# A change to a kernel

A Trainium2 kernel in raw Bass. Each change is traced through the code before it is run; then its result is given, and at the end why.

## The inputs

The reference program's inputs, by name, type and shape:

~~~text
x: float32 [4, 256, 256]
ctx_512: float32 [4, 256, 64]
g_xattn: float32 [1]
g_ffn: float32 [1]
L0_xattn_W0: float32 [8, 64, 32]
L0_xattn_a_self0: float32 [8, 32]
L0_xattn_a_neigh0: float32 [8, 32]
L0_xattn_b0: float32 [8, 32]
L0_xattn_W1: float32 [8, 256, 32]
L0_xattn_a_self1: float32 [8, 32]
L0_xattn_a_neigh1: float32 [8, 32]
L0_xattn_b1: float32 [8, 32]
L0_ffn_w_router: float32 [8, 256]
L0_ffn_wg: float32 [8, 640, 256]
L0_ffn_wu: float32 [8, 640, 256]
L0_ffn_wd: float32 [8, 256, 640]
L0_ffn_sg: float32 [2, 640, 256]
L0_ffn_su: float32 [2, 640, 256]
L0_ffn_sd: float32 [2, 256, 640]
~~~

## The kernel

This version passes the check below. Parts that the changes do not touch are left out, as marked.

~~~python
import itertools
from contextlib import ExitStack
import concourse.bass as bass
from concourse import mybir
F32 = mybir.dt.float32
BF16 = mybir.dt.bfloat16
U32 = mybir.dt.uint32
I32 = mybir.dt.int32
ALU = mybir.AluOpType
ACT = mybir.ActivationFunctionType
AX = mybir.AxisListType
P = 128
B, N, D = 4, 256, 256
F_IN = 64
HEADS, FO = 8, 32
E, NSH, I = 8, 2, 640
T = B * N
HV = N // P
TT = T // P
KC = D // P
IC = I // P
TOPK = 2
SLOT_TILES = TOPK * TT + E - 1
REGION = T + P
REGIONS = E + 1
ROW = D + 8
W_COL, ID_COL = D, D + 1
QUAD = 4
UNITS = HV * HEADS // QUAD
LAYERS = 2
LEAK = 0.2
MASK = 1e10
EPS = 1e-5
BIG = 3.0e38
GU = 2 * I
W_GU, W_DOWN = KC * GU, IC * D
W_EXP = W_GU + W_DOWN
# ... lines 38 to 47 stand in the diff
RING = 3
WEIGHTS_AHEAD = 2
PEELED = 4
ROUTED_LOOPS = (SLOT_TILES - WEIGHTS_AHEAD - PEELED) // SLOTS_IN
N_PARAMS = 2 * LAYERS * D + 2
QUADS = HEADS // QUAD
ORDER = ((0, 0), (1, 0), (2, 0), (0, 1), (3, 0), (1, 1), (2, 1), (3, 1))
STREAM = len(ORDER)
ALL_UNITS = STREAM * UNITS
# ... lines 57 to 64 stand in the diff
    return UNITS * (ORDER.index((n, 1)) + 1) + steps
TURN_X_NORM = {step_after(n, UNITS): n for n in range(PAIR)}
COPY_X_NORM = {step_after(n, UNITS + 1): n for n in range(PAIR)}
CHOOSE = {step_after(n, UNITS + 2 + k): (n, k) for n in range(PAIR) for k in range(2)}
# ... lines 69 to 74 stand in the diff
    if w < FIRST_FILL:
        return ()
    if w < SECOND_FILL:
        first = 2 * (w - FIRST_FILL) - 1
        return tuple((0, s) if 0 <= s < PIECES + len(DOWNS) else None for s in (first, first + 1))
    first = 2 * (w - SECOND_FILL) - 1
# ... lines 81 to 91 stand in the diff
        def bank(name, shape, dt=F32):
            return stack.enter_context(nc.psum_tensor(name, shape, dt))[(slice(None),) * len(shape)]
        def sem(name):
            return stack.enter_context(nc.semaphore(name))
# ... lines 96 to 106 left out
        gate_tanh = sb("gate_tanh", [P, 3, N])
        gate_silu = sb("gate_silu", [P, 3, N])
        y_sb = sb("y_sb", [P, HV, D])
# ... lines 110 to 117 stand in the diff
            for s in shape[1:]:
                n *= s
            n = n if dt == F32 else (n + 1) // 2
            a = scratch_at[0]
            scratch_at[0] = a + n
            assert scratch_at[0] <= E * W_EXP
            v = weights[:, a:a + n]
            if dt != F32:
                v = v.bitcast(dt)
            if len(shape) == 3:
                v = v.rearrange("p (a b) -> p a b", a=shape[1])
            return v
        x_in = [carve([P, HV, D]) if n < PAIR else sb(f"x_in{n}", [P, HV, D]) for n in range(B)]
        spare_in = tile_in.rearrange("p s r -> p (s r)")
        spare_t = tile_t.rearrange("p s k n -> p (s k n)")
        mask = [carve([P, HV, D]) for n in range(PAIR)] + [
            spare_in[:, n * HV * D:(n + 1) * HV * D].rearrange("p (h d) -> p h d", h=HV) for n in range(B - PAIR)]
# ... lines 135 to 145 stand in the diff
        sums = carve([P, PAIR, HV * HEADS])
        o_inv = carve([P, HV * HEADS])
        invb = carve([P, QUADS, N])
# ... lines 149 to 156 left out
        wa_prod = [att_exp] + elu
        a_of = params_sb[:, 0:2 * LAYERS * D].rearrange("p (l s h f) -> p l s h f", l=LAYERS, s=SIDES, h=HEADS)
        gates = params_sb[:, 2 * LAYERS * D:2 * LAYERS * D + 2]
# ... lines 160 to 173 stand in the diff
        ld_ctx = [sem(f"ld_ctx{c}") for c in range(PAIR)]
        ld_shared = sem("ld_shared")
# ... lines 176 to 188 stand in the diff
        sums_inverted, invb_turned, invb_copied = sem("sums_inverted"), sem("invb_turned"), sem("invb_copied")
        h0_ready, h1_ready, h1_turned, h1_read = sem("h0_ready"), sem("h1_ready"), sem("h1_turned"), sem("h1_read")
        ld_bias, bias_ready = sem("ld_bias"), sem("bias_ready")
        x_norm_ready, x_norm_turned, x_norm_copied = sem("x_norm_ready"), sem("x_norm_turned"), sem("x_norm_copied")
        rows_copied, router_ready, router_exped = sem("rows_copied"), sem("router_ready"), sem("router_exped")
        both_ready, ranks_ready, ranks_read = sem("both_ready"), sem("ranks_ready"), sem("ranks_read")
        sent_ready, st_early_rows, st_late_rows = sem("sent_ready"), sem("st_early_rows"), sem("st_late_rows")
        gu_ready, tanh_ready, silu_ready, hid_ready = sem("gu_ready"), sem("tanh_ready"), sem("silu_ready"), sem("hid_ready")
        y_ready, y_saved, st_base = sem("y_ready"), sem("y_saved"), sem("st_base")
        fill_step, st_fill, table_ready = sem("fill_step"), sem("st_fill"), sem("table_ready")
        r_gu, r_tanh, r_silu, r_hid = sem("r_gu"), sem("r_tanh"), sem("r_silu"), sem("r_hid")
        r_y, r_ysb = sem("r_y"), sem("r_ysb")
        r_ld = [sem(f"r_ld{i}") for i in range(SLOTS_IN)]
# ... lines 202 to 209 left out
        before = sb("before", [P, HV * E])
        next_row = sb("next_row", [P, E])
        pos_f = sb("pos_f", [P, TOPK, HV])
        pos = sb("pos", [P, B, TOPK, HV], U32)
        token_id = sb("token_id", [P, HV])
# ... lines 215 to 219 left out
        expert_i = sb("expert_i", [P, SLOT_TILES], I32)
        row_i = sb("row_i", [P, SLOT_TILES], I32)
        ramp_pri = sb("ramp_pri", [P, E])
# ... lines 223 to 229 stand in the diff
        pad_row = sb("pad_row", [P, ROW])
        zero_row = sb("zero_row", [P, D])
        block = stack.enter_context(nc.Block())
        @block.sync
        def _(sp):
            def load_ctx(n):
                sp.dma_start(ctx_sb[n % PAIR][0:F_IN, :], ctx_t[n]).then_inc(ld_ctx[n % PAIR], 16)
            def load_x(n):
                sp.dma_start(x_in[n], x[n * N:(n + 1) * N, :].rearrange("(h p) d -> p h d", p=P)).then_inc(ld_x[n], 16)
            first = LAYERS * D
            sp.dma_start(params_sb[0:F_IN, 0:first],
                         params[0:first].rearrange("(o d) -> o d", o=1).to_broadcast([F_IN, first])).then_inc(ld_params0, 16)
# ... lines 242 to 245 left out
                [P, N_PARAMS - first])).then_inc(ld_params, 16)
            sp.dma_start(w1_sb, w1.rearrange("(k p) n -> p k n", p=P)).then_inc(ld_w1, 16)
            sp.dma_start(bias[:, 0, :], bias_t).then_inc(ld_bias, 16)
# ... lines 249 to 265 stand in the diff
            sp.wait_ge(x_norm_ready, HV * B)
            sp.wait_ge(y_saved, PAIR)
            sp.wait_ge(st_early_rows, 16 * TOPK * HV * PAIR)
# ... lines 269 to 274 stand in the diff
            FULL = SLOT_TILES // SLOTS_IN - 1
            with sp.Fori(1, 1 + FULL) as q:
                for s in range(SLOTS_IN):
                    j = SLOTS_IN * q + s
                    sp.wait_ge(r_add, 16 * (j - SLOTS_IN + 1))
                    load_tile(j, s)
            for j in range(SLOTS_IN * (1 + FULL), SLOT_TILES):
                sp.wait_ge(r_add, 16 * (j - SLOTS_IN + 1))
                load_tile(j, j % SLOTS_IN)
            sp.wait_ge(r_add, 16 * SLOT_TILES)
# ... lines 285 to 311 stand in the diff
            pool.memset(pad_row, 0.0).then_inc(fill_step, 1)
            pool.wait_ge(fill_step, 2)
            pool.iota(pad_row[:, ID_COL:ID_COL + 1].bitcast(I32), pattern=[[0, 1]], base=T,
                      channel_multiplier=1).then_inc(fill_step, 1)
            for n in range(B):
                for k in range(TOPK):
                    pool.memset(rows[n][k][:, :, ID_COL + 1:ROW], 0.0).then_inc(ramp_ready, 1)
# ... lines 319 to 334 left out
            def make_mask(n, c):
                pool.wait_ge(inv_ready, n + 1)
                for half in range(HV):
                    pool.tensor_scalar(mask[n][:, half, :], x_in[n][:, half, :], stats[c][:, half, 6:7], stats[c][:, half, 7:8],
                                       ALU.subtract, ALU.mult).then_inc(mask_step, 1)
                pool.wait_ge(mask_step, HV * (n + 1))
                pool.tensor_scalar(mask[n], mask[n], 1.0, MASK, ALU.subtract, ALU.mult).then_inc(mask_ready, 1)
            for n in range(B):
                power(n, n % PAIR)
                make_mask(n, n % PAIR)
                if n == 1:
                    pool.wait_ge(ld_w1, 16)
                    pool.wait_ge(ld_params, 16)
                    for k in range(KC):
                        pool.tensor_tensor(wa_prod[1 + k].rearrange("p a (h f) -> p a h f", f=FO),
                                           w1_sb[:, k, :].rearrange("p (s h f) -> p s h f", s=1, h=HEADS).to_broadcast([P, SIDES, HEADS, FO]),
# ... lines 351 to 357 stand in the diff
                power(B + n, n % PAIR)
# ... lines 359 to 364 stand in the diff
                pool.sem_inc(pool_passed, 1)
                pool.indirect_dma_start(
                    out=out, out_offset=bass.IndirectOffsetOnAxis(ap=tile_in[:, slot, ID_COL:ID_COL + 1].bitcast(U32), axis=0),
                    in_=y_sb[:, y_slot, :], in_offset=None, compute_op=ALU.add).then_inc(r_add, 16)
# ... lines 369 to 375 left out
        def _(pe):
            def feature_sources(L):
                n, layer = ORDER[L]
                if layer == 0:
# ... lines 380 to 402 stand in the diff
                if L > 0:
                    pe.wait_ge(feat_copied, L)
                if L >= PAIR:
                    pe.wait_ge(invb_copied, L - 1)
                src = feature_sources(L)
                for half in range(HV):
                    for k, (v, w, wa) in enumerate(src):
# ... lines 410 to 434 stand in the diff
                mm.then_inc(probs_turned, 1)
            def weigh(w):
                L, u = w // UNITS, w % UNITS
                half, quad = u // 2, u % 2
                if u == 0:
                    pe.wait_ge(feat_copied, L + 1)
# ... lines 441 to 443 left out
                for m in range(HV):
                    for i in range(QUAD):
                        h = quad * QUAD + i
                        mm = pe.matmul(ps_o[i * FO:(i + 1) * FO, quad * N + half * P:quad * N + (half + 1) * P],
# ... lines 448 to 452 left out
            def turn_rows(src, done):
                for half in range(HV):
                    for k in range(KC):
                        mm = pe.transpose(ps_t[:, (k * HV + half) * P:(k * HV + half + 1) * P],
                                          src[:, half, k * P:(k + 1) * P], ident)
                mm.then_inc(done, 1)
            def spread_inverse(L):
# ... lines 460 to 463 left out
                for quad in range(QUADS):
                    for half in range(HV):
                        a = half * HEADS + quad * QUAD
                        v = inv_wide[:, a:a + QUAD, :].rearrange("p h f -> p (h f)")
                        mm = pe.transpose(ps_f[:, quad * N + half * P:quad * N + (half + 1) * P], v, ident)
                mm.then_inc(invb_turned, 1)
            def turn_h1(L):
                n = ORDER[L][0]
                pe.wait_ge(h1_ready, n + 1)
                for half in range(HV):
                    for quad in range(QUADS):
                        mm = pe.transpose(ps_t[:, half * D + quad * P:half * D + (quad + 1) * P],
# ... lines 476 to 480 left out
            def router(n, dst):
                pe.wait_ge(x_norm_copied, n + 1)
                for half in range(HV):
                    for k in range(KC):
                        mm = pe.matmul(dst[:, half * E:(half + 1) * E], x_norm_t[n % PAIR][:, k, half * P:(half + 1) * P],
# ... lines 486 to 495 left out
            def gate_up(n, i, dst):
                base = SHARED_AT + i // IC * W_GU
                for part, col in enumerate(gate_col(i % IC)):
                    for k in range(KC):
                        a = base + k * GU + col
                        mm = pe.matmul(dst[:, part * N:(part + 1) * N], weights[:, a:a + P],
                                       x_norm_t[n % PAIR][:, k, :], start=(k == 0), stop=(k == KC - 1))
                mm.then_inc(gu_ready, 1)
            def down(n, half, e, dst):
                for i in range(IC):
                    a = SHARED_DOWN_AT + e * W_DOWN + i * D
                    mm = pe.matmul(dst, hid_shared[:, e, i, half * P:(half + 1) * P], weights[:, a:a + D],
                                   start=(e == 0 and i == 0), stop=(e == NSH - 1 and i == IC - 1))
                if half == HV - 1 and e == NSH - 1:
                    mm.then_inc(y_ready, 1)
            def shared_piece(n, i):
                m = PIECES * (n - 1) + i
                if i == 0:
# ... lines 514 to 521 stand in the diff
            def filler(slot):
                n, piece = slot
                if n > 0:
                    shared_piece(n, piece)
                    return
                if piece == 0:
# ... lines 528 to 559 stand in the diff
                        pe.wait_ge(router_exped, 2)
# ... lines 561 to 585 stand in the diff
            def shared_down(n, e, half):
                pe.wait_ge(hid_ready, PIECES * n + IC * (e + 1))
                if e == 0 and half == 0:
                    pe.wait_ge(probs_copied, ALL_UNITS)
# ... lines 590 to 595 left out
            pe.wait_ge(invb_copied, STREAM)
# ... lines 597 to 623 left out
            def turn_in(q, r):
# ... lines 625 to 628 left out
                for k in range(KC):
                    mm = pe.transpose(ps_t[:, k * P:(k + 1) * P], tile_in[:, r % SLOTS_IN, k * P:(k + 1) * P], ident)
                mm.then_inc(r_xt, 1)
            def gate_chunk(q, r, c):
# ... lines 633 to 639 left out
                for i in range(cw // P):
                    for part, col in enumerate(gate_col(c0 // P + i)):
                        for k in range(KC):
                            a = k * GU + col
                            mm = pe.matmul(ps_chunk[c][:, part * cw + i * P:part * cw + (i + 1) * P], ring[r % RING][:, a:a + P],
# ... lines 645 to 649 left out
            def down_tile(q, r):
# ... lines 651 to 655 left out
                for i in range(IC):
                    mm = pe.matmul(ps_o[:, 0:D], hid_t[:, r % 2, i * P:(i + 1) * P],
# ... lines 658 to 678 left out
            pe.wait_ge(y_saved, B)
# ... lines 680 to 684 left out
            for s in range(PEELED + SLOTS_IN * ROUTED_LOOPS, SLOT_TILES + 1):
                step(0, s)
        @block.scalar
# ... lines 688 to 698 stand in the diff
                act.wait_ge(feat_ready, L + 1)
# ... lines 700 to 708 stand in the diff
                for i in range(QUAD):
                    v = logits[:, w % AHEAD, i * N:(i + 1) * N]
                    s = u * QUAD + i
                    ins = act.activation(v, v, ACT.Exp, bias=neg_max[:, w % AHEAD, i:i + 1], scale=-1.0,
                                         accum_out=sums[:, L % PAIR, s:s + 1])
                ins.then_inc(probs_ready, 1)
            def copy_turned(w):
                act.wait_ge(probs_turned, w + 1)
                act.activation(probs_t[:, w % 2, :], ps_pt, ACT.Copy).then_inc(probs_copied, 1)
# ... lines 718 to 722 left out
            def elu_exponent(L):
                act.wait_ge(o_read, L + 1)
                for quad in range(QUADS):
                    ins = act.activation(att_exp[:, quad, :], att[:, quad, :], ACT.Exp, bias=bias_col(0, ORDER[L][1], quad))
                ins.then_inc(exp_ready, 1)
            def copy_x_norm(n):
                act.wait_ge(x_norm_turned, n + 1)
                act.activation(x_norm_t[n % PAIR].rearrange("p k n -> p (k n)"), ps_t, ACT.Copy).then_inc(x_norm_copied, 1)
            def router_exponent(n, src):
# ... lines 732 to 734 left out
                act.activation(router_exp, src[:, 0:HV * E].rearrange("p (a e) -> p a e", a=HV), ACT.Exp, scale=-1.0).then_inc(router_exped, 1)
            def tanh_piece(n, i, s):
                act.wait_ge(gu_ready, PIECES * n + i + 1)
                act.activation(gate_tanh[:, s, :], ps_chunk[s][:, 0:N], ACT.Tanh, scale=0.5).then_inc(tanh_ready, 1)
# ... lines 739 to 755 stand in the diff
                    copy_x_norm(COPY_X_NORM[w])
                if u == 2 and 2 <= L + 1 < STREAM:
                    copy_features(L + 1)
                if w + 1 < ALL_UNITS:
                    exponent(w + 1)
                if slots_now and slots_now[0] and slots_now[0][1] < PIECES:
                    tanh_piece(*slots_now[0], piece_bank(*slots_now[0]))
# ... lines 763 to 768 stand in the diff
                    tanh_piece(*slots_now[1], piece_bank(*slots_now[1]))
                if w == SECOND_FILL:
# ... lines 771 to 826 left out
        def _(dve):
            count = [0]
            def link(ins):
                count[0] += 1
                ins.then_inc(dstep, 1)
# ... lines 832 to 846 stand in the diff
                project(0, F_IN, True)
            def project_second(k):
                dve.wait_ge(prod_ready, k)
                project(k, P, k == KC)
            def row_stats(src, c, nth):
                for half in range(HV):
                    dve.bn_stats(stats[c][:, half, 0:6], src[:, half, :]).then_inc(bn_ready, 1)
                dve.wait_ge(bn_ready, HV * (nth + 1))
                for half in range(HV):
                    ins = dve.bn_aggr(stats[c][:, half, 6:8], stats[c][:, half, 0:6])
                link(ins)
                dve.tensor_scalar(stats[c][:, :, 7:8], stats[c][:, :, 7:8], EPS, None, ALU.add).then_inc(var_ready, 1)
            def mask_stats(n):
                dve.wait_ge(ld_x[n], 16)
# ... lines 861 to 881 stand in the diff
                    ins = dve.tensor_tensor_reduce(v, v, mask[n][:, u // 2, :], -1.0, BIG, ALU.add, ALU.min,
                                                   neg_max[:, w % AHEAD, i:i + 1])
                ins.then_inc(max_ready, 1)
            def invert_sums(L):
                dve.wait_ge(probs_ready, UNITS * (L + 1))
# ... lines 887 to 889 left out
            def divide(L):
# ... lines 891 to 893 left out
                dve.tensor_tensor(att, ps_o.rearrange("p (a n) -> p a n", a=QUADS), invb, ALU.mult).then_inc(o_read, 1)
                dve.wait_ge(o_read, L + 1)
                for quad in range(QUADS):
                    ins = dve.tensor_scalar(elu[c][:, quad, :], att[:, quad, :], bias_col(1, ORDER[L][1], quad),
                                            bias_col(2, ORDER[L][1], quad), ALU.max, ALU.add)
                link(ins)
            def end_elu(L):
                n, layer = ORDER[L]
# ... lines 902 to 927 left out
            def save_base(n, src):
                dve.wait_ge(y_ready, n + 1)
                if n > 0:
                    dve.wait_ge(st_base, 16 * n)
                dve.scalar_tensor_tensor(out=y_sb, in0=src, scalar=tanh_gates[:, 1:2], in1=x_in[n],
                                         op0=ALU.mult, op1=ALU.add).then_inc(y_saved, 1)
# ... lines 934 to 954 left out
            def place(n, src):
# ... lines 956 to 960 left out
                dve.tensor_tensor(next_row, next_row, src[:, HV * E:(HV + 1) * E], ALU.add).then_inc(ranks_read, 1)
                dve.wait_ge(ranks_read, n + 1)
                dve.wait_ge(rows_copied, n + 1)
                for k in range(TOPK):
# ... lines 965 to 968 left out
                    link(dve.tensor_tensor(sel[:, k, :], sel[:, k, :], before, ALU.mult))
                    link(dve.tensor_reduce(pos_f[:, k, :], te(sel[:, k, :]), AX.X, ALU.add))
# ... lines 971 to 976 stand in the diff
                                       ramp_128.rearrange("p (o t) -> p o t", o=1).to_broadcast([P, E, TT]), ALU.is_gt))
                link(dve.tensor_reduce(tiles_r[:, 0, :], ev, AX.X, ALU.add))
# ... lines 979 to 993 left out
                dve.scalar_tensor_tensor(out=row_i, in0=expert_f, scalar=float(REGION), in1=start_r,
                                         op0=ALU.mult, op1=ALU.add).then_inc(table_ready, 1)
            def filled_piece(slot):
                if slot and slot[1] < PIECES:
                    shared_piece(*slot, piece_bank(*slot))
            def tail_piece(n, i):
# ... lines 1000 to 1016 stand in the diff
                    mask_max(w + 3)
                if slots_now:
# ... lines 1019 to 1041 left out
                    choose(*CHOOSE[w])
                if w == PLACE_FIRST:
                    place(0, ps_t)
# ... lines 1045 to 1051 stand in the diff
            place(1, ps_f)
            tail_piece(1, FILLED + 1)
            add_attention(3)
# ... lines 1055 to 1104 left out
def kernel(x, ctx_512, g_xattn, g_ffn, L0_xattn_W0, L0_xattn_a_self0, L0_xattn_a_neigh0, L0_xattn_b0,
# ... lines 1106 to 1135 left out
        "w_shared": np.concatenate([a for part in all_rows(L0_ffn_sg, L0_ffn_su, L0_ffn_sd) for a in part], -1),
    }
    arrays = {n: np.ascontiguousarray(a) for n, a in arrays.items()}
# ... lines 1139 to 1144 stand in the diff
    r = run_bass_kernel_spmd(nc, [arrays], core_ids=[0])
    return r.results[0]["out"][0:T].reshape(B, N, D)
~~~

## The check

Each version is built for the chip and then run in the instruction-level simulator with its race detector on. The run must end, and the outputs must be finite and agree with the reference within bounds. A version can fail by a data race, a semaphore race, a deadlock, NaN or inf, wrong values, a read of memory that it has not written, or a refusal by the build. The simulator fills memory that was never written with NaN and refuses most reads of bytes that still belong to an earlier tile.

## Change 1, to the kernel above

~~~diff
--- before.py
+++ after.py
@@ -38,10 +38,11 @@
 SHARED_AT = E * W_EXP
 SHARED_DOWN_AT = SHARED_AT + NSH * W_GU
 GATE_CHUNKS = ((0, 256), (256, 256), (512, 128))
-PARTS = 3
 SIDES = 2
-PART_ROWS = 32 * PARTS
-RAMPS = 16
+KINDS = 2
+T_ROWS = KINDS * HEADS
+T_AT, S_AT, WA_COLS = SIDES * HEADS, SIDES * HEADS + T_ROWS, SIDES * HEADS + T_ROWS + HEADS
+RAMPS = 17
 PIECES = NSH * IC
 DOWNS = ((0, 0), (0, 1), (1, 0), (1, 1))
 SLOTS_IN = 6
@@ -57,8 +58,6 @@
 LAST = STREAM - 1
 PAIR = 2
 AHEAD = 4
-def layers_before(L, layer):
-    return sum(1 for n, l in ORDER[:max(L, 0)] if l == layer)
 def second_layer(L):
     return 0 <= L < STREAM and ORDER[L][1] == 1
 def step_after(n, steps):
@@ -69,6 +68,14 @@
 PLACE_FIRST = step_after(0, 2 * UNITS + 1)
 def routers_before(w):
     return sum(1 for at in COPY_X_NORM if at < w)
+def layer_of(n, layer):
+    return ORDER.index((n, layer))
+def nodes_at(L):
+    ready = UNITS * (L - 2)
+    if ORDER[L][1] == 1:
+        ready = max(ready, UNITS * (layer_of(ORDER[L][0], 0) + 1) + 2)
+    return ready
+NODES_AT = {nodes_at(L): L for L in range(PAIR, STREAM)}
 FIRST_FILL = step_after(0, UNITS + 1)
 SECOND_FILL = step_after(1, UNITS + 1)
 def filler_slots(w):
@@ -81,11 +88,11 @@
     return tuple((1, s) if s >= 0 else None for s in (first, first + 1))
 FILLED = 2 * (ALL_UNITS - SECOND_FILL) - 1
 def piece_bank(n, i):
-    return (PIECES * (n - 1) + i) % 3 if n > 0 else 0
+    return (PIECES * (n - 1) + i) % 3 if n > 0 else i % 2
 def gate_col(i):
     c0, cw = GATE_CHUNKS[i * P // 256]
     return 2 * c0 + i * P - c0, 2 * c0 + cw + i * P - c0
-def build(nc, x, ctx_t, w0, w1, params, bias_t, w_router, w_routed, w_shared, slots, out):
+def build(nc, x, ctx_t, w0, w1, params, bias_t, w_router, w_routed, w_shared, t_rows, slots, out):
     with ExitStack() as stack:
         def sb(name, shape, dt=F32):
             return stack.enter_context(nc.sbuf_tensor(name, shape, dt))[(slice(None),) * len(shape)]
@@ -110,8 +117,8 @@
         tile_in = sb("tile_in", [P, SLOTS_IN, ROW])
         tile_t = sb("tile_t", [P, 2, KC, P])
         w1_sb = sb("w1_sb", [P, KC, D])
-        wa_sb = sb("wa_sb", [P, 1 + KC, PART_ROWS])
-        LATE = 5
+        wa_sb = sb("wa_sb", [P, 1 + KC, WA_COLS])
+        LATE = 7
         scratch_at = [(E - LATE) * W_EXP]
         def carve(shape, dt=F32):
             n = 1
@@ -135,11 +142,10 @@
         ctx_sb = [carve([P, N]) for c in range(PAIR)]
         w0_sb = carve([P, D])
         params_sb = carve([P, N_PARAMS])
-        pick_self = carve([P, HEADS, N], BF16)
-        pick_neigh = carve([P, HEADS, P], BF16)
+        t_wide = [carve([P, QUADS * KINDS, QUAD * N]) for c in range(PAIR)]
+        t_few = [carve([P, N]) for c in range(PAIR)]
+        s_cols = [carve([P, HV, HEADS]) for c in range(PAIR)]
         feat = [carve([P, HV, D]) for c in range(PAIR)]
-        parts_t = [carve([P, N], BF16) for c in range(PAIR)]
-        rest = carve([P, N])
         logits = carve([P, AHEAD, QUAD * N])
         probs_t = carve([P, 2, QUAD * HV * P])
         neg_max = carve([P, AHEAD, QUAD])
@@ -160,14 +166,15 @@
         def bias_col(kind, layer, quad):
             a = layer * QUADS + quad
             return bias[:, kind, a:a + 1]
-        ps_z = bank("ps_z", [P, 2, 512])
+        ps_c = bank("ps_c", [P, 2, 512])
         ps_pt = bank("ps_pt", [P, QUAD * HV * P])
         ps_y = ps_pt.rearrange("p (h c d) -> p h c d", h=HV, c=PAIR)
         ps_f = bank("ps_f", [P, 512])
         ps_t = bank("ps_t", [P, 512])
         ps_o = bank("ps_o", [P, 512])
-        ps_gu = bank("ps_gu", [P, 512])
-        ps_chunk = (ps_gu, ps_z[:, 0, :], ps_z[:, 1, :])
+        ps_n = bank("ps_n", [P, 512])
+        ps_chunk = (ps_c[:, 0, :], ps_c[:, 1, :], ps_n)
+        ps_wide = (ps_c.rearrange("p a n -> p (a n)"), ps_pt)
         ld_w0, ld_w1, ld_router = sem("ld_w0"), sem("ld_w1"), sem("ld_router")
         ld_params0, ld_params = sem("ld_params0"), sem("ld_params")
         ld_x = [sem(f"ld_x{n}") for n in range(B)]
@@ -176,13 +183,18 @@
         ld_expert = [sem(f"ld_expert{e}") for e in range(E)]
         ring_filled = sem("ring_filled")
         const_step, ident_ready = sem("const_step"), sem("ident_ready")
-        pick8_ready, pick_ready, ramp_ready = sem("pick8_ready"), sem("pick_ready"), sem("ramp_ready")
+        ramp_ready = sem("ramp_ready")
+        wide_ready, wide_copied, wide_scaled = sem("wide_ready"), sem("wide_copied"), sem("wide_scaled")
+        nodes_ready, t_copied, s_copied = sem("nodes_ready"), sem("t_copied"), sem("s_copied")
+        st_t = sem("st_t")
+        ld_t = [[sem(f"ld_t{c}{quad}") for quad in range(QUADS)] for c in range(PAIR)]
+        pads_ready, st_pads = sem("pads_ready"), sem("st_pads")
         gates_ready, prod_ready, wa_step, wa_ready = sem("gates_ready"), sem("prod_ready"), sem("wa_step"), sem("wa_ready")
         dstep, bn_ready, var_ready, inv_ready, mask_ready = sem("dstep"), sem("bn_ready"), sem("var_ready"), sem("inv_ready"), sem("mask_ready")
         mask_step = sem("mask_step")
         pool_passed = sem("pool_passed")
-        node_scores, feat_ready, feat_copied, parts_ready = sem("node_scores"), sem("feat_ready"), sem("feat_copied"), sem("parts_ready")
-        z_ready, z_copied, bent_ready, max_ready = sem("z_ready"), sem("z_copied"), sem("bent_ready"), sem("max_ready")
+        feat_ready, feat_copied = sem("feat_ready"), sem("feat_copied")
+        bent_ready, max_ready = sem("bent_ready"), sem("max_ready")
         probs_ready, probs_turned = sem("probs_ready"), sem("probs_turned")
         probs_copied = sem("probs_copied")
         o_ready, o_read, exp_ready = sem("o_ready"), sem("o_read"), sem("exp_ready")
@@ -223,7 +235,8 @@
         ramp_region = sb("ramp_region", [P, E])
         ramp_128 = sb("ramp_128", [P, TT])
         ramp_tile = sb("ramp_tile", [P, SLOT_TILES])
-        pick8 = sb("pick8", [P, SIDES, HEADS])
+        pad_pos = sb("pad_pos", [P, E], U32)
+        ramp_row = sb("ramp_row", [P, 1])
         below = sb("below", [P, P], BF16)
         ones_bf = sb("ones_bf", [P, P], BF16)
         minus_half = sb("minus_half", [P, HV])
@@ -249,17 +262,34 @@
             sp.dma_start(router_w, w_router.rearrange("(k p) e -> p k e", p=P)).then_inc(ld_router, 16)
             for n in range(PAIR, B):
                 load_x(n)
-            for n in range(PAIR, B):
-                sp.wait_ge(feat_ready, n - PAIR + 1)
-                load_ctx(n)
+            def spread_rows(L):
+                c = L % PAIR
+                sp.wait_ge(t_copied, L)
+                sp.dma_start(t_rows[L], t_few[c][0:T_ROWS, :]).then_inc(st_t, 16)
+                if L >= PAIR:
+                    sp.wait_ge(max_ready, UNITS * (L - 1))
+                sp.wait_ge(st_t, 16 * L)
+                for quad in range(QUADS):
+                    half = KINDS * QUAD
+                    src = t_rows[L, quad * half:(quad + 1) * half, :].rearrange("(o r) n -> o (r n)", o=1)
+                    sp.dma_start(t_wide[c][:, quad * KINDS:(quad + 1) * KINDS, :].rearrange("p k n -> p (k n)"),
+                                 src.to_broadcast([P, half * N])).then_inc(ld_t[c][quad], 16)
+            sp.wait_ge(feat_ready, 1)
+            load_ctx(2)
+            spread_rows(1)
+            sp.wait_ge(feat_ready, 2)
+            load_ctx(3)
+            spread_rows(2)
             sp.dma_start(weights[:, SHARED_AT:SHARED_AT + NSH * W_EXP], w_shared).then_inc(ld_shared, 16)
+            spread_rows(3)
             sp.wait_ge(fill_step, 3)
             fill = pad_row.rearrange("p (o r) -> p o r", o=1).to_broadcast([P, REGION // P, ROW])
-            for e in range(REGIONS):
-                sp.dma_start(slots[e * REGION:(e + 1) * REGION, :].rearrange("(k p) r -> p k r", p=P), fill).then_inc(st_fill, 16)
+            sp.dma_start(slots[E * REGION:(E + 1) * REGION, :].rearrange("(k p) r -> p k r", p=P), fill).then_inc(st_fill, 16)
             sp.dma_start(out[T:T + P, :], zero_row).then_inc(st_fill, 16)
             for e in range(E - LATE):
                 sp.dma_start(weights[:, e * W_EXP:(e + 1) * W_EXP], w_routed[e]).then_inc(ld_expert[e], 16)
+            for L in range(4, STREAM):
+                spread_rows(L)
             def load_tile(j, slot):
                 row = sp.value_load(row_i[0:1, bass.ds(j, 1)], min_val=0, max_val=REGION * REGIONS - P)
                 sp.dma_start(tile_in[:, slot, :], slots[bass.ds(row, P), :]).then_inc(r_ld[slot], 16)
@@ -269,6 +299,8 @@
             for e in range(E - LATE, E):
                 sp.dma_start(weights[:, e * W_EXP:(e + 1) * W_EXP], w_routed[e]).then_inc(ld_expert[e], 16)
             sp.wait_ge(st_late_rows, 16 * TOPK * HV * (B - PAIR))
+            sp.wait_ge(st_fill, 16 * 2)
+            sp.wait_ge(st_pads, 16 * E)
             sp.wait_ge(table_ready, 1)
             for j in range(SLOTS_IN):
                 load_tile(j, j)
@@ -285,27 +317,18 @@
         @block.gpsimd
         def _(pool):
             pool.memset(ident, 0.0).then_inc(const_step, 1)
-            pool.memset(pick8, 0.0).then_inc(const_step, 1)
             pool.memset(wa_sb, 0.0).then_inc(const_step, 1)
             pool.memset(minus_half, -0.5).then_inc(const_step, 1)
-            pool.wait_ge(const_step, 4)
+            pool.wait_ge(const_step, 3)
             pool.affine_select(out=ident, in_=ident, compare_op=ALU.not_equal, fill=1.0, base=0,
                                pattern=[[-1, P]], channel_multiplier=1).then_inc(ident_ready, 1)
-            for part in range(PARTS):
-                if part > 0:
-                    pool.wait_ge(pick8_ready, SIDES * part)
-                for side in range(SIDES):
-                    v = pick8[:, side, :]
-                    pool.affine_select(out=v, in_=v, compare_op=ALU.not_equal, fill=1.0,
-                                       base=-(32 * part + side * HEADS), pattern=[[-1, HEADS]],
-                                       channel_multiplier=1).then_inc(pick8_ready, 1)
             pool.memset(ones_bf, 1.0).then_inc(ramp_ready, 1)
             pool.memset(below, 1.0).then_inc(const_step, 1)
-            pool.wait_ge(const_step, 5)
+            pool.wait_ge(const_step, 4)
             pool.affine_select(out=below, in_=below, compare_op=ALU.is_gt, fill=0.0, base=0,
                                pattern=[[1, P]], channel_multiplier=-1).then_inc(ramp_ready, 1)
             for ramp, step, first, mult in ((ramp_pri, -1, E, 0), (ramp_128, P, 0, 0), (ramp_tile, 1, 0, 0),
-                                            (ramp_region, REGION, 0, 0), (next_row, REGION, 0, 0), (token_id, P, 0, 1)):
+                                            (ramp_region, REGION, 0, 0), (next_row, REGION, 0, 0), (token_id, P, 0, 1), (ramp_row, 0, 0, 1)):
                 pool.iota(ramp, pattern=[[step, ramp.shape[1]]], base=first, channel_multiplier=mult,
                           allow_small_or_imprecise_dtypes=True).then_inc(ramp_ready, 1)
             pool.memset(zero_row, 0.0).then_inc(fill_step, 1)
@@ -351,7 +374,6 @@
                                            a_of[:, 1], ALU.mult).then_inc(prod_ready, 1)
             for n in range(B):
                 if n == 2:
-                    pool.wait_ge(st_fill, 16 * (REGIONS + 1))
                     send_rows(0)
                 if n == 3:
                     send_rows(1)
@@ -359,6 +381,12 @@
                 copy_rows(n)
             for n in range(PAIR, B):
                 send_rows(n)
+            pool.wait_ge(fill_step, 3)
+            pool.wait_ge(pads_ready, 1)
+            for e in range(E):
+                pool.indirect_dma_start(out=slots, out_offset=bass.IndirectOffsetOnAxis(ap=pad_pos[:, e:e + 1], axis=0),
+                                        in_=pad_row, in_offset=None).then_inc(st_pads, 16)
+            pool.wait_ge(st_fill, 16 * 2)
             pool.wait_ge(st_base, 16 * B)
             def add_tile(j, slot, y_slot):
                 pool.wait_ge(r_ysb, j + 1)
@@ -380,23 +408,34 @@
                     v = ctx_sb[n % PAIR]
                     return [(v[0:F_IN, :], w0_sb[0:F_IN, :], wa_sb[0:F_IN, 0, :])]
                 return [(h0_t[n][:, k, :], w1_sb[:, k, :], wa_sb[:, 1 + k, :]) for k in range(KC)]
-            def score_nodes(L):
+            def sources_ready(L):
                 n, layer = ORDER[L]
                 if layer == 0:
                     pe.wait_ge(ld_ctx[n % PAIR], 16 * (n // PAIR + 1))
                 else:
                     pe.wait_ge(wa_ready, 2)
                     pe.wait_ge(h0_ready, n + 1)
+            def nodes(L):
+                sources_ready(L)
                 if L > 0:
-                    pe.wait_ge(parts_ready, L)
-                if layers_before(L - 2, 1):
-                    pe.wait_ge(h1_read, layers_before(L - 2, 1))
-                if routers_before(UNITS * (L - 1) - 1):
-                    pe.wait_ge(router_exped, routers_before(UNITS * (L - 1) - 1))
+                    pe.wait_ge(s_copied, L)
+                if L > 1:
+                    pe.wait_ge(t_copied, L - 1)
                 src = feature_sources(L)
-                for k, (v, w, wa) in enumerate(src):
-                    mm = pe.matmul(ps_t[0:PART_ROWS, 0:N], wa, v, start=(k == 0), stop=(k == len(src) - 1))
-                mm.then_inc(node_scores, 1)
+                for half in range(HV):
+                    for k, (v, w, wa) in enumerate(src):
+                        mm = pe.matmul(ps_n[:, N + half * HEADS:N + (half + 1) * HEADS], v[:, half * P:(half + 1) * P],
+                                       wa[:, S_AT:S_AT + HEADS], start=(k == 0), stop=(k == len(src) - 1))
+                if L > 0:
+                    for k, (v, w, wa) in enumerate(src):
+                        mm = pe.matmul(ps_n[0:T_ROWS, 0:N], wa[:, T_AT:T_AT + T_ROWS], v, start=(k == 0), stop=(k == len(src) - 1))
+                mm.then_inc(nodes_ready, 1)
+            def first_wide(quad):
+                v, w, wa = feature_sources(0)[0]
+                for i in range(QUAD):
+                    a = T_AT + quad * KINDS * QUAD + i
+                    mm = pe.matmul(ps_wide[quad][:, i * N:(i + 1) * N], wa[:, a:a + 1].to_broadcast([F_IN, P]), v, start=True, stop=True)
+                mm.then_inc(wide_ready, 1)
             def features(L):
                 if ORDER[L][1] == 1:
                     pe.wait_ge(ld_w1, 16)
@@ -410,25 +449,11 @@
                         mm = pe.matmul(ps_f[:, half * D:(half + 1) * D], v[:, half * P:(half + 1) * P], w,
                                        start=(k == 0), stop=(k == len(src) - 1))
                 mm.then_inc(feat_ready, 1)
-            def scores(w):
-                L, u = w // UNITS, w % UNITS
-                half, quad = u // 2, u % 2
-                v = parts_t[L % PAIR]
-                if u == 0:
-                    pe.wait_ge(parts_ready, L + 1)
-                if w > 0:
-                    pe.wait_ge(z_copied, w)
-                for pair in range(QUAD // 2):
-                    h = quad * QUAD + 2 * pair
-                    pe.matmul(ps_z[:, pair, :], v[0:PART_ROWS, half * P:(half + 1) * P],
-                              pick_self[0:PART_ROWS, h:h + 2, :], start=True, stop=False, skip_group_check=True)
-                    for i in range(2):
-                        mm = pe.matmul(ps_z[:, pair, i * N:(i + 1) * N], pick_neigh[0:PART_ROWS, h + i, :],
-                                       v[0:PART_ROWS, :], start=False, stop=True, skip_group_check=True)
-                mm.then_inc(z_ready, 1)
             def turn(w):
                 pe.wait_ge(probs_ready, w + 1)
-                if w > 0:
+                if w == 0:
+                    pe.wait_ge(wide_copied, QUADS)
+                else:
                     pe.wait_ge(probs_copied, w)
                 for i in range(QUAD * HV):
                     mm = pe.transpose(ps_pt[:, i * P:(i + 1) * P], logits[:, w % AHEAD, i * P:(i + 1) * P], ident)
@@ -514,8 +539,9 @@
                     pe.wait_ge(x_norm_copied, n + 1)
                 if m == 0:
                     pe.wait_ge(y_saved, 1)
-                if m == 1:
-                    pe.wait_ge(z_copied, ALL_UNITS)
+                if m == 2:
+                    pe.wait_ge(t_copied, STREAM - 1)
+                    pe.wait_ge(s_copied, STREAM)
                 if m >= 3:
                     pe.wait_ge(hid_ready, PIECES * n + i - 2)
                 gate_up(n, i, ps_chunk[piece_bank(n, i)])
@@ -528,32 +554,29 @@
                     pe.wait_ge(ld_shared, 16)
                     pe.wait_ge(x_norm_copied, n + 1)
                 if piece < PIECES:
-                    if piece > 0:
-                        pe.wait_ge(hid_ready, PIECES * n + piece)
-                    gate_up(n, piece, ps_gu)
+                    if piece >= 2:
+                        pe.wait_ge(hid_ready, PIECES * n + piece - 1)
+                    gate_up(n, piece, ps_chunk[piece_bank(n, piece)])
                 else:
                     half, e = DOWNS[piece - PIECES]
                     if piece == PIECES:
                         pe.wait_ge(hid_ready, PIECES * (n + 1))
-                    down(n, half, e, ps_gu[:, half * D:(half + 1) * D])
+                    down(n, half, e, ps_chunk[0][:, half * D:(half + 1) * D])
             pe.wait_ge(ident_ready, 1)
             pe.wait_ge(ld_w0, 16)
             pe.wait_ge(wa_ready, 1)
-            score_nodes(0)
+            sources_ready(0)
+            first_wide(0)
+            nodes(0)
+            first_wide(1)
+            nodes(1)
             features(0)
-            pe.wait_ge(pick_ready, 2)
-            scores(0)
-            score_nodes(1)
-            scores(1)
-            scores(2)
             features(1)
-            scores(3)
             for w in range(ALL_UNITS):
                 L, u = w // UNITS, w % UNITS
                 slots_now = filler_slots(w)
                 turn(w)
                 if u == 2 and second_layer(L - 1):
-                    pe.wait_ge(parts_ready, min(L + 2, STREAM))
                     if w > PLACE_FIRST:
                         pe.wait_ge(ranks_read, 1)
                     if routers_before(w) > 1:
@@ -561,25 +584,20 @@
                     turn_h1(L - 1)
                 if slots_now and slots_now[0]:
                     filler(slots_now[0])
-                if u != 0 and w + UNITS < ALL_UNITS:
-                    scores(w + UNITS)
                 if w > 0:
                     weigh(w - 1)
+                if w in NODES_AT:
+                    nodes(NODES_AT[w])
                 if u == 1 and 2 <= L + 1 < STREAM:
                     features(L + 1)
                 if w in COPY_X_NORM:
                     router(COPY_X_NORM[w], ps_t)
                 if w == PLACE_FIRST:
-                    pe.wait_ge(parts_ready, STREAM)
                     ranks(0, ps_t)
                 if slots_now and slots_now[1]:
                     filler(slots_now[1])
                 if u == 3:
                     spread_inverse(L)
-                    if L + 2 < STREAM:
-                        score_nodes(L + 2)
-                if u == 0 and w + UNITS < ALL_UNITS:
-                    scores(w + UNITS)
                 if w in TURN_X_NORM:
                     pe.wait_ge(h1_read, TURN_X_NORM[w] + 1)
                     turn_x_norm(TURN_X_NORM[w])
@@ -688,11 +706,6 @@
         def _(act):
             act.dma_start(w0_sb[0:F_IN, :], w0).then_inc(ld_w0, 16)
             act.dma_start(ctx_sb[0][0:F_IN, :], ctx_t[0]).then_inc(ld_ctx[0], 16)
-            act.wait_ge(pick8_ready, SIDES * PARTS)
-            act.activation(pick_self, pick8[:, 0, :].rearrange("p (h o) -> p h o", o=1).to_broadcast([P, HEADS, N]),
-                           ACT.Copy).then_inc(pick_ready, 1)
-            act.activation(pick_neigh, pick8[:, 1, :].rearrange("p (h o) -> p h o", o=1).to_broadcast([P, HEADS, P]),
-                           ACT.Copy).then_inc(pick_ready, 1)
             act.wait_ge(ld_params, 16)
             act.activation(tanh_gates, gates, ACT.Tanh).then_inc(gates_ready, 1)
             def copy_features(L):
@@ -700,9 +713,18 @@
                 if L >= PAIR:
                     act.wait_ge(o_ready, L - PAIR + 1)
                 act.activation(feat[L % PAIR].rearrange("p a d -> p (a d)"), ps_f, ACT.Copy).then_inc(feat_copied, 1)
-            def copy_scores(w):
-                act.wait_ge(z_ready, w + 1)
-                act.activation(logits[:, w % AHEAD, :], ps_z.rearrange("p a n -> p (a n)"), ACT.Copy).then_inc(z_copied, 1)
+            def copy_first_wide(quad):
+                act.wait_ge(wide_ready, quad + 1)
+                act.activation(t_wide[0][:, KINDS * quad, :], ps_wide[quad], ACT.Copy).then_inc(wide_copied, 1)
+            def copy_nodes(L):
+                act.wait_ge(nodes_ready, L + 1)
+                if L >= PAIR:
+                    act.wait_ge(max_ready, UNITS * (L - 1))
+                act.activation(s_cols[L % PAIR].rearrange("p a h -> p (a h)"), ps_n[:, N:N + HV * HEADS], ACT.Copy).then_inc(s_copied, 1)
+                if L > PAIR:
+                    act.wait_ge(st_t, 16 * (L - PAIR))
+                if L > 0:
+                    act.activation(t_few[L % PAIR][0:T_ROWS, :], ps_n[0:T_ROWS, 0:N], ACT.Copy).then_inc(t_copied, 1)
             def exponent(w):
                 L, u = w // UNITS, w % UNITS
                 act.wait_ge(max_ready, w + 1)
@@ -739,17 +761,16 @@
             def store_base(n):
                 act.wait_ge(y_saved, n + 1)
                 act.dma_start(out[n * N:(n + 1) * N, :].rearrange("(h p) d -> p h d", p=P), y_sb).then_inc(st_base, 16)
+            copy_first_wide(0)
+            copy_nodes(0)
+            copy_first_wide(1)
+            copy_nodes(1)
             copy_features(0)
-            copy_scores(0)
-            copy_scores(1)
             exponent(0)
-            copy_scores(2)
             copy_features(1)
             for w in range(ALL_UNITS):
                 L, u = w // UNITS, w % UNITS
                 slots_now = filler_slots(w)
-                if w + 3 < ALL_UNITS:
-                    copy_scores(w + 3)
                 if u == 0 and L > 0:
                     copy_inverse(L - 1)
                 if w in COPY_X_NORM:
@@ -763,6 +784,8 @@
                 if u == 1 and L > 0:
                     elu_exponent(L - 1)
                 copy_turned(w)
+                if w in NODES_AT:
+                    copy_nodes(NODES_AT[w])
                 if w in COPY_X_NORM:
                     router_exponent(COPY_X_NORM[w], ps_t)
                 if slots_now and slots_now[1] and slots_now[1][1] < PIECES:
@@ -832,15 +855,20 @@
                 dve.wait_ge(dstep, count[0])
             def project(k, np_, layer_done):
                 prod = wa_prod[k].rearrange("p a b -> p (a b)")[0:np_, :]
-                link(dve.tensor_reduce(wa_sb[0:np_, k, 0:SIDES * HEADS], prod.rearrange("p (s f) -> p s f", f=FO), AX.X, ALU.add))
-                for part in range(1, PARTS):
-                    ins = dve.tensor_copy(wa_sb[0:np_, k, 32 * part:32 * part + SIDES * HEADS], wa_sb[0:np_, k, 0:SIDES * HEADS])
+                wa = wa_sb[0:np_, k, :]
+                link(dve.tensor_reduce(wa[:, 0:SIDES * HEADS], prod.rearrange("p (s f) -> p s f", f=FO), AX.X, ALU.add))
+                own = wa[:, 0:HEADS]
+                neigh = wa[:, HEADS:SIDES * HEADS].rearrange("p (q i) -> p q i", q=QUADS)
+                both = wa[:, T_AT:T_AT + T_ROWS].rearrange("p (q k i) -> p q k i", q=QUADS, k=KINDS)
+                dve.tensor_copy(both[:, :, 0, :], neigh)
+                dve.tensor_scalar(both[:, :, 1, :], neigh, LEAK, None, ALU.mult)
+                ins = dve.tensor_scalar(wa[:, S_AT:S_AT + HEADS], own, 1.0 - LEAK, None, ALU.mult)
                 if layer_done:
                     ins.then_inc(wa_ready, 1)
             def project_first():
                 dve.wait_ge(ld_params0, 16)
                 dve.wait_ge(ld_w0, 16)
-                dve.wait_ge(const_step, 4)
+                dve.wait_ge(const_step, 3)
                 prod = wa_prod[0].rearrange("p a (h f) -> p a h f", f=FO)[0:F_IN]
                 link(dve.tensor_tensor(prod, w0_sb[0:F_IN, :].rearrange("p (s h f) -> p s h f", s=1, h=HEADS).to_broadcast([F_IN, SIDES, HEADS, FO]),
                                        a_of[0:F_IN, 0], ALU.mult))
@@ -861,21 +889,31 @@
                 if n >= PAIR:
                     dve.wait_ge(mask_ready, n - PAIR + 1)
                 row_stats(x_in[n], n % PAIR, n)
-            def split_scores(L):
-                dve.wait_ge(node_scores, L + 1)
-                v, z = parts_t[L % PAIR], ps_t[0:PART_ROWS, 0:N]
-                link(dve.tensor_copy(v[0:PART_ROWS, :], z))
-                link(dve.tensor_tensor(rest[0:PART_ROWS, :], z, v[0:PART_ROWS, :], ALU.subtract))
-                link(dve.tensor_copy(v[0:64, :], rest[0:64, :]))
-                dve.tensor_tensor(v[0:32, :], rest[0:32, :], v[0:32, :], ALU.subtract).then_inc(parts_ready, 1)
+            def scale_first_wide(quad):
+                dve.wait_ge(wide_copied, quad + 1)
+                dve.tensor_scalar(t_wide[0][:, KINDS * quad + 1, :], t_wide[0][:, KINDS * quad, :], LEAK, None, ALU.mult
+                                  ).then_inc(wide_scaled, 1)
             def mask_max(w):
                 L, u = w // UNITS, w % UNITS
                 n, layer = ORDER[L]
+                half, quad, c = u // 2, u % 2, L % PAIR
+                if w >= AHEAD:
+                    dve.wait_ge(probs_turned, w - AHEAD + 1)
+                if u == 0:
+                    dve.wait_ge(s_copied, L + 1)
+                if L == 0:
+                    dve.wait_ge(wide_scaled, quad + 1)
+                else:
+                    dve.wait_ge(ld_t[c][quad], 16 * ((L + 1) // PAIR if c else L // PAIR))
+                for i in range(QUAD):
+                    h = quad * QUAD + i
+                    ins = dve.scalar_tensor_tensor(out=logits[:, w % AHEAD, i * N:(i + 1) * N],
+                                                   in0=t_wide[c][:, KINDS * quad, i * N:(i + 1) * N],
+                                                   scalar=s_cols[c][:, half, h:h + 1],
+                                                   in1=t_wide[c][:, KINDS * quad + 1, i * N:(i + 1) * N], op0=ALU.add, op1=ALU.max)
+                ins.then_inc(bent_ready, 1)
                 if u == 0 and layer == 0:
                     dve.wait_ge(mask_ready, n + 1)
-                dve.wait_ge(z_copied, w + 1)
-                z = logits[:, w % AHEAD, :]
-                dve.scalar_tensor_tensor(out=z, in0=z, scalar=LEAK, in1=z, op0=ALU.mult, op1=ALU.max).then_inc(bent_ready, 1)
                 dve.wait_ge(bent_ready, w + 1)
                 for i in range(QUAD):
                     v = logits[:, w % AHEAD, i * N:(i + 1) * N]
@@ -971,6 +1009,7 @@
                 link(dve.tensor_scalar(token_id, token_id, float(N), None, ALU.add))
                 dve.tensor_copy(pos[:, n, :, :], pos_f).then_inc(sent_ready, 1)
             def make_table():
+                dve.tensor_tensor(pad_pos, next_row, ramp_row.to_broadcast([P, E]), ALU.add).then_inc(pads_ready, 1)
                 ev = cmp_r[:, 0:E * TT].rearrange("p (e t) -> p e t", e=E)
                 link(dve.tensor_tensor(fill_r, next_row, ramp_region, ALU.subtract))
                 link(dve.tensor_tensor(ev, fill_r.rearrange("p (e o) -> p e o", o=1).to_broadcast([P, E, TT]),
@@ -1000,17 +1039,15 @@
                 shared_piece(n, i, piece_bank(n, i))
             project_first()
             mask_stats(0)
-            split_scores(0)
+            scale_first_wide(0)
             mask_max(0)
             mask_stats(1)
+            scale_first_wide(1)
             mask_max(1)
-            split_scores(1)
             mask_max(2)
             for w in range(ALL_UNITS):
                 L, u = w // UNITS, w % UNITS
                 slots_now = filler_slots(w)
-                if u == 0 and 2 <= L + 1 < STREAM:
-                    split_scores(L + 1)
                 if u == 3:
                     invert_sums(L)
                 if w + 3 < ALL_UNITS:
@@ -1045,7 +1082,7 @@
                 if slots_now:
                     filled_piece(slots_now[1])
                 if w == SECOND_FILL - 1:
-                    save_base(0, ps_gu.rearrange("p (h d) -> p h d", h=HV))
+                    save_base(0, ps_chunk[0].rearrange("p (h d) -> p h d", h=HV))
             divide(LAST)
             tail_piece(1, FILLED)
             end_elu(LAST)
@@ -1139,6 +1176,7 @@
     nc = bacc.Bacc("TRN2", target_bir_lowering=False, num_devices=1)
     args = {n: nc.dram_tensor(n, a.shape, mybir.dt.from_np(a.dtype), kind="ExternalInput").ap()
             for n, a in arrays.items()}
+    args["t_rows"] = nc.dram_tensor("t_rows", (STREAM, T_ROWS, N), mybir.dt.float32, kind="Internal").ap()
     args["slots"] = nc.dram_tensor("slots", (REGIONS * REGION, ROW), mybir.dt.float32, kind="Internal").ap()
     args["out"] = nc.dram_tensor("out", (T + P, D), mybir.dt.float32, kind="ExternalOutput").ap()
     build(nc, **args)
~~~

### Trace

1. Hunks in order.
- Constants: PARTS goes; KINDS=2, T_ROWS=16, T_AT=16, S_AT=32, WA_COLS=40 and RAMPS=17 arrive.
- Helpers: NODES_AT is added, and piece_bank for n=0 becomes i%2.
- Storage: wa_sb shrinks, LATE goes from 5 to 7, and t_wide, t_few and s_cols are carved.
- PSUM: ps_z and ps_gu become ps_c (2 banks) and ps_n.
- Semaphores: pads_ready, st_pads, st_t, ld_t[c][quad], nodes_ready, t_copied, s_copied and wide_* are new.
- sp: spread_rows goes through DRAM t_rows; only region E of slots is filled; st_fill and st_pads are waited before tiles.
- pool: pick8 goes, ramp_row and eight pad scatters arrive, and the st_fill wait moves.
- pe: nodes and first_wide replace score_nodes and scores, and ps_t waits are dropped.
- act: copy_nodes and copy_first_wide are added.
- dve: project, mask_max and make_table change; save_base reads ps_chunk[0].

2. Space. W_EXP = 2560+1280 = 3840 words. Scratch grows from 19200 to 26880 words, +7680. Removed: 1024+512+256+256 = 2048. Added: t_wide 2*4096, t_few 512, s_cols 32, so 8736. Net +6688 is below +7680, and the old carve passed its assert. Banks: 2+2+1+1+1+1 = 8, all of PSUM.

3. Does scratch overlap a weight load? The early loop now loads expert 0 only, words 0 to 3839, and scratch begins at 3840. Experts 1 to 7 load after `sp.wait_ge(x_norm_ready, HV * B)` and spread_rows(7), whose `st_t` wait covers t_few. The last t_wide and s_cols reads precede x_norm_ready on dve.

4. Arithmetic. The old logit is max(z, 0.2z) with z=s+t. The new one is max(t+0.8s, 0.2t), which is the old minus 0.2s. That term is constant along a row, and the softmax runs along the row, so it cancels. Column order in `both` is (quad, kind, head). t_few rows quad*8..+8 flatten to kind then head, as `t_wide[c][:, KINDS * quad, i * N:...]` reads them. first_wide uses a = 16+8*quad+i, kind 0.

5. Constants. const_step gets ident, wa_sb and minus_half = 3; below is the 4th, issued after pool waited 3, so dve's `wait_ge(const_step, 3)` is met only by those three. ramp_ready: 2 + 7 + 8 = 17 = RAMPS. Its waiting line is left out.

6. Start. UNITS=4. PE: first_wide(0) to ps_c, nodes(0), first_wide(1) to ps_pt, nodes(1) after s_copied>=1. Each head's 256 columns stay in one bank, and each matmul is its own finished group, so a later start clears nothing still needed. In nodes, the two s halves and the T rows share the ps_n bank, but each group ends before the next starts. Act follows the same order. turn(0) waits `wide_copied, QUADS` before rewriting ps_pt. dve reads t_wide[0] only after its own wide_scaled wait.

7. Node schedule. ORDER gives NODES_AT = {0:2, 6:3, 8:4, 12:5, 16:6, 22:7}. Can copy_nodes block for ever? At w=0 it needs max_ready 4; dve mask_max(3) runs at w=0 needing only L=0 data. At w=8 it needs 12; mask_max(11) needs probs_turned 8, and turn(7) is past. At w=12 and 16 the shape repeats. At w=6 and 22 the values 8 and 24 are already reached at dve steps 4 and 20. No circle there.

8. h0_ready at w=6 and w=22. nodes(7) waits h0_ready 4, produced by end_elu(4) in unseen dve lines. Could dve reach it only after filled_piece(slot 1), piece 2, which PE issues after nodes(7)? PE at w=26 already waits h1_ready in turn_h1(5) ahead of both fillers, so end_elu of the layer before is complete ahead of slot 0 at u=2 in that same schedule. The placing line is left out, but this relation makes the circle unlikely.

9. ld_t values. L=1: 16*(2//2)=16; L=2: 16; L=3: 32; L=4: 32; L=7: 64. Each pair (c,quad) has one DMA per layer, with max_ready between reuses. spread_rows(L) for L>=2 waits max_ready 4(L-1), so layer L-2 has been read. st_t never has two stores in flight, since sp waits 16*L first. t_few reuse waits `st_t, 16 * (L - PAIR)`. The last layer's first need is mask_max(28) at dve step 25, fed by nodes(7) at 22.

10. ctx reuse. load_ctx(2) waits feat_ready 1, after nodes(0), both first_wides and features(0) in PE order, which the Trainium skill's TensorE page gives for matmuls. load_ctx(3) waits 2, after nodes(1) and features(1).

11. Dropped ps_t waits. Users: turn_h1(3) w=18, turn_x_norm(0) w=20, router(0) w=21, ranks(0) w=25, turn_h1(5) w=26, turn_x_norm(1) w=28, router(1) w=29, turn_h1(6) w=30. w=20 and 28 wait h1_read; w=21 waits x_norm_copied; w=26 waits ranks_read 1; w=30 has router_exped 2. ranks(0) after the router(0) read rests on its both_ready-type wait, whose line is left out; ranks consume choose's result, which follows router_exped.

12. Chunk banks. Piece i of n=0 uses ps_c[i%2] and waits hid_ready i-1, so piece i-2 is done. Downs start after hid_ready 10 and fill ps_chunk[0], which save_base(0) reads. Piece m=0 waits y_saved 1; m=1 uses bank 1, last used by piece 9, covered by hid_ready 10; m=2 uses ps_n and waits t_copied 7 and s_copied 8, the totals. m=3 waits 11.

13. logits slot w%4: dve now writes it first and waits probs_turned w-3, which is turn(w-4), itself after exponent(w-4).

14. Pads. With c rows in region e, tiles read rows up to 128*ceil(c/128)-1, at most c+126. Pads write c..c+127, at most T+127 = REGION-1. pad_row is complete at fill_step 3, and load_tile waits `st_pads, 16 * E` and `st_fill, 16 * 2` (one slots fill, one out fill). Pad ids T+p are distinct within a tile. next_row is complete under the ranks_read wait.

15. Are scatters unordered with the region-E fill? They touch rows below 8*REGION while the fill is 8*REGION up, so bytes are disjoint. Only a checker taking an indirect target as the whole tensor would object; the printed lines do not settle that. Pool adds to out follow `st_fill, 16 * 2` and st_base.

16. Weighing. Nothing printed leads to a fault. The riskiest new access is the tile load from slots that are no longer prefilled, closed by `sp.wait_ge(st_pads, 16 * E)`. Next are the t_wide reloads, closed by the max_ready and ld_t waits. Residual doubt lies in step 8's unseen lines and step 15's disjoint writes. The forecast is a pass.

Verdict before the run: it passes the check (chance of passing: 80 in 100).

### Result

The version passed the check. It also gave the right result on a Trainium2 chip.

## Why change 1 passed

A near version failed with a data race:

~~~text
PsumBankConflict: PSUM bank conflict (core 0): Activation READ(ps_n) and the earlier PE WRITE(ps_n) both use PSUM bank 7, partitions 0-31, and nothing orders them: the earlier instruction is PE instruction #7 and engine Activation is only synchronized with PE instructions through #6.
Prior Instruction I-722 :  PE Matmult wait:S[ld_ctx1]>=16 out=[dt.float32@ps_n_set:[[512, 16], [1, 256]]] in=[dt.float32@weights_set+6144:[[38400, 64], [1, 256]], dt.float32@wa_sb_set+16:[[120, 64], [1, 16]]] start_tensor_calc=True stop_tensor_calc=True tile_size=(64, 32) tile_position=(0, 0)  update:S[t_ready]++1
[cut]
~~~

From that version to this one (the hunks that bear on the fault; one other is left out):

~~~diff
--- before.py
+++ after.py
@@ -416,16 +416,10 @@
                     pe.wait_ge(wa_ready, 2)
                     pe.wait_ge(h0_ready, n + 1)
-            def neighbour_rows(L):
-                sources_ready(L)
-                if L > 1:
-                    pe.wait_ge(t_copied, L - 1)
-                src = feature_sources(L)
-                for k, (v, w, wa) in enumerate(src):
-                    mm = pe.matmul(ps_n[0:T_ROWS, 0:N], wa[:, T_AT:T_AT + T_ROWS], v, start=(k == 0), stop=(k == len(src) - 1))
-                mm.then_inc(t_ready, 1)
-            def self_columns(L):
+            def nodes(L):
                 sources_ready(L)
                 if L > 0:
                     pe.wait_ge(s_copied, L)
+                if L > 1:
+                    pe.wait_ge(t_copied, L - 1)
                 src = feature_sources(L)
                 for half in range(HV):
@@ -433,5 +427,8 @@
                         mm = pe.matmul(ps_n[:, N + half * HEADS:N + (half + 1) * HEADS], v[:, half * P:(half + 1) * P],
                                        wa[:, S_AT:S_AT + HEADS], start=(k == 0), stop=(k == len(src) - 1))
-                mm.then_inc(s_ready, 1)
+                if L > 0:
+                    for k, (v, w, wa) in enumerate(src):
+                        mm = pe.matmul(ps_n[0:T_ROWS, 0:N], wa[:, T_AT:T_AT + T_ROWS], v, start=(k == 0), stop=(k == len(src) - 1))
+                mm.then_inc(nodes_ready, 1)
             def first_wide(quad):
                 v, w, wa = feature_sources(0)[0]
@@ -571,8 +568,7 @@
             sources_ready(0)
             first_wide(0)
-            self_columns(0)
-            neighbour_rows(1)
+            nodes(0)
             first_wide(1)
-            self_columns(1)
+            nodes(1)
             features(0)
             features(1)
@@ -592,6 +588,5 @@
                     weigh(w - 1)
                 if w in NODES_AT:
-                    self_columns(NODES_AT[w])
-                    neighbour_rows(NODES_AT[w])
+                    nodes(NODES_AT[w])
                 if u == 1 and 2 <= L + 1 < STREAM:
                     features(L + 1)
@@ -722,14 +717,13 @@
                 act.wait_ge(wide_ready, quad + 1)
                 act.activation(t_wide[0][:, KINDS * quad, :], ps_wide[quad], ACT.Copy).then_inc(wide_copied, 1)
-            def copy_self(L):
-                act.wait_ge(s_ready, L + 1)
+            def copy_nodes(L):
+                act.wait_ge(nodes_ready, L + 1)
                 if L >= PAIR:
                     act.wait_ge(max_ready, UNITS * (L - 1))
                 act.activation(s_cols[L % PAIR].rearrange("p a h -> p (a h)"), ps_n[:, N:N + HV * HEADS], ACT.Copy).then_inc(s_copied, 1)
-            def copy_neighbour(L):
-                act.wait_ge(t_ready, L)
                 if L > PAIR:
                     act.wait_ge(st_t, 16 * (L - PAIR))
-                act.activation(t_few[L % PAIR][0:T_ROWS, :], ps_n[0:T_ROWS, 0:N], ACT.Copy).then_inc(t_copied, 1)
+                if L > 0:
+                    act.activation(t_few[L % PAIR][0:T_ROWS, :], ps_n[0:T_ROWS, 0:N], ACT.Copy).then_inc(t_copied, 1)
             def exponent(w):
                 L, u = w // UNITS, w % UNITS
@@ -769,8 +763,7 @@
                 act.dma_start(out[n * N:(n + 1) * N, :].rearrange("(h p) d -> p h d", p=P), y_sb).then_inc(st_base, 16)
             copy_first_wide(0)
-            copy_self(0)
-            copy_neighbour(1)
+            copy_nodes(0)
             copy_first_wide(1)
-            copy_self(1)
+            copy_nodes(1)
             copy_features(0)
             exponent(0)
@@ -793,6 +786,5 @@
                 copy_turned(w)
                 if w in NODES_AT:
-                    copy_self(NODES_AT[w])
-                    copy_neighbour(NODES_AT[w])
+                    copy_nodes(NODES_AT[w])
                 if w in COPY_X_NORM:
                     router_exponent(COPY_X_NORM[w], ps_t)
~~~

The easiest place to break is `ps_n`, one 2 KiB bank holding self scores in columns 256 to 271 and neighbour rows in columns 0 to 255. PE writes both and Activation copies both. The PSUM skill page says a TensorE write and a ScalarE read of one bank and quadrant must not overlap, even at disjoint columns; that rule decides the case, and the message applies it.

The near version signalled `s_ready` after the self columns, then issued `neighbour_rows(1)` without waiting for the copy. Four matmuls of `first_wide(0)` and two of `self_columns(0)` make six; #7 is the neighbour matmul, with output 16 by 256 and `t_ready`. Activation was ordered only through #6. The message does not print the reading instruction; `copy_self(0)` is likely.

Here `nodes` increments `nodes_ready` only on its last matmul, and `copy_nodes(L)` waits for L+1 before either read. `nodes(0)` writes no neighbour rows, so nothing follows into `ps_n` until `nodes(1)`. In the other direction, `nodes(L)` waits `s_copied` at L and `t_copied` at L-1, which are all reads of the previous call. The later user, shared piece m=2, waits `t_copied` 7 and `s_copied` 8. The simulator and the chip run both gave right results.

The trace in hindsight. The forecast was right. One clause is false as worded, without harm: step 6 says dve reads `t_wide[0]` only after its `wide_scaled` wait, but `scale_first_wide` reads the kind 0 columns after `wide_copied` alone; only `mask_max` waits `wide_scaled`. Step 6 came nearest to the decisive place: it noted `nodes(1)` after `s_copied` 1, but examined only matmul groups in `ps_n`, never Activation reading while PE writes the same bank. Step 12 did close the later reuse by m=2. Step 16 named the `slots` load as riskiest instead. Recounted and correct: scratch net 6688 against 7680, `RAMPS` 17, the `NODES_AT` map, and the `ld_t` values. Step 8 rested on an inference about unseen `end_elu` lines, and step 11 on a left-out wait in `ranks`; step 14's `next_row` order rests on where `make_table` is called, which is left out too. The pass settles step 15: the checker accepts the pad scatters beside the region fill.

To carry over. When two results share one PSUM bank, check that the reader's wait covers the last TensorE write issued to that bank before the read, and that the next write waits for every read, even where the columns are disjoint.
